# A change to a kernel

A Trainium2 kernel in raw Bass. Each change is traced through the code before it is run; then its result is given, and at the end why.

## The inputs

From the reference program:

~~~python
kernel_name = 'mk_xattn_ffn_d4_seqx_r8_f9d2dc'
~~~

The reference program's inputs, by name, type and shape:

~~~text
x: float32 [16, 128, 256]
ctx_2048: float32 [16, 128, 256]
fside_S2_0: float32 [128]
mask_SxS2_bc0: bool [128, 128]
mask_BxS2_bk0: bool [16, 128]
L0_xattn_Wq: float32 [256, 256]
L0_xattn_bq: float32 [256]
L0_xattn_Wk: float32 [64, 256]
L0_xattn_bk: float32 [64]
L0_xattn_Wv: float32 [64, 256]
L0_xattn_bv: float32 [64]
L0_xattn_Wo: float32 [256, 256]
L0_xattn_bo: float32 [256]
L0_ffn_w_gate: float32 [1024, 256]
L0_ffn_w_up: float32 [1024, 256]
L0_ffn_w_down: float32 [256, 1024]
L1_xattn_k: float32 [16, 256]
L1_ffn_w_norm: float32 [256]
L1_ffn_w_router: float32 [256, 32]
L1_ffn_w_gate: float32 [32, 256, 176]
L1_ffn_w_up: float32 [32, 256, 176]
L1_ffn_w_down: float32 [32, 176, 256]
L1_ffn_sw_gate: float32 [256, 704]
L1_ffn_sw_up: float32 [256, 704]
L1_ffn_sw_down: float32 [704, 256]
L1_ffn_w_shared_gate: float32 [256, 1]
L2_xattn_Wq: float32 [256, 256]
L2_xattn_Wk: float32 [64, 256]
L2_xattn_Wv: float32 [64, 256]
L2_xattn_Wfc: float32 [256, 256]
L2_xattn_bfc: float32 [256]
L2_ffn_Wr: float32 [16, 256]
L2_ffn_bias: float32 [16]
L2_ffn_Wg: float32 [16, 256, 128]
L2_ffn_Wu: float32 [16, 256, 128]
L2_ffn_Wd: float32 [16, 128, 256]
L2_ffn_sWg: float32 [256, 128]
L2_ffn_sWu: float32 [256, 128]
L2_ffn_sWd: float32 [128, 256]
L3_ffn_gate_kernel: float32 [256, 8]
L3_ffn_wi_0: float32 [8, 256, 256]
L3_ffn_wi_1: float32 [8, 256, 256]
L3_ffn_wo: float32 [8, 256, 256]
~~~

## The kernel

This version passes the check below. Parts that the changes do not touch are left out, as marked.

~~~python
import itertools
from contextlib import ExitStack, contextmanager
import numpy as np
import concourse.bass as bass
from concourse import mybir
P = 128
B = 16
T = B * P
D = 256
KC = D // P
H, HD = 32, 8
G = 8
R = H // G
W4 = 4 * P
LN_EPS = 1e-5
NEG = -1e30
F32 = mybir.dt.float32
BF16 = mybir.dt.bfloat16
U8 = mybir.dt.uint8
# ... lines 20 to 68 left out
class Core:
    def __init__(self, nc, ctx, dram):
        self.nc, self.ctx, self.dram = nc, ctx, dram
# ... lines 72 to 77 left out
        self.rows = nc.dram_tensor("expert_rows", (T, D), F32, kind="Internal").ap()
        self.results = nc.dram_tensor("expert_results", (MAX_SLOTS, D), F32, kind="Internal").ap()
        self.ffn_in = [ctx.enter_context(nc.semaphore(f"ffn_in{n}")) for n in range(3)]
        self.had_in = ctx.enter_context(nc.semaphore("had_in"))
        self.k_rows = nc.dram_tensor("k_rows", (B, G * HD, P), F32, kind="Internal").ap()
        self.xin_in = [ctx.enter_context(nc.semaphore(f"xin_in{r}")) for r in range(2 * RING)]
        self.gathered = [ctx.enter_context(nc.semaphore(f"gathered{r}")) for r in range(RING)]
        self.result_out = [ctx.enter_context(nc.semaphore(f"result_out{r}")) for r in range(RING)]
        self.n_xin_in, self.n_gathered = [0] * 2 * RING, [0] * RING
        self.n_result_out = 0
        self.cleared = ctx.enter_context(nc.semaphore("results_cleared"))
        self.conv_in = ctx.enter_context(nc.semaphore("conv_in"))
        self.x_out = ctx.enter_context(nc.semaphore("x_out"))
        self.experts_in = {n: ctx.enter_context(nc.semaphore(f"{n}_experts_in")) for n in ("l2f", "l3f")}
# ... lines 92 to 94 left out
        self.head_of_row = self.sb("head_of_row", [P, R])
        self.odd_head_of_row = self.sb("odd_head_of_row", [P, 2])
        self.early = ctx.enter_context(ExitStack())
# ... lines 98 to 102 left out
        self.w_all = self.sb("w_all", [P, P, 6], F32, self.early)
        self.w_mean, self.w_scale = (self.sb(n, [P, 3], F32, self.early) for n in ("w_mean", "w_scale"))
        self.w_sums = nc.dram_tensor("weight_sums", (P, 6), F32, kind="Internal").ap()
        self.sums_out, self.sums_in = (ctx.enter_context(nc.semaphore(n)) for n in ("sums_out", "sums_in"))
        self.ctxT = self.sb("ctxT_all", [P, KC, B, P], F32, self.early)
# ... lines 108 to 113 stand in the diff
        return (ctx or self.ctx).enter_context(self.nc.psum_tensor(name, shape, dt))
    def sem(self, name, ctx):
        s = ctx.enter_context(self.nc.semaphore(name))
        self.stage_sems.append(s.num)
        return s
    @contextmanager
    def stage(self):
        self.stage_sems = []
        with ExitStack() as st:
            yield st
        nums = sorted(self.stage_sems)
        first = nums[0]
        for n, following in zip(nums, nums[1:] + [-1]):
            if following != n + 1:
                self.nc.gpsimd.sem_clear(range(first, n + 1))
                first = following
    def xt(self, b):
        return self.x[:, bass.ds(b * D, D)]
def keep_busy(pe, core, out, n):
    for _ in range(n):
        pe.matmul(out[:, 0:W4].rearrange("p (r k) -> p r k", r=4), core.identb[:, :],
                  core.identb[:, :].unsqueeze(1).broadcast_to([P, 4, P]), start=True, stop=True)
# ... lines 136 to 145 left out
def normalise(dve, core, out, b):
    return dve.tensor_scalar(out, core.xt(b), core.stats[:, bass.ds(b, 1), 0], core.rstd[:, bass.ds(b, 1)],
                             ALU.subtract, ALU.mult)
def load_inputs(core):
    nc, dram = core.nc, core.dram
# ... lines 151 to 164 stand in the diff
            pool.memset(core.ident[:, :], 0.0).then_inc(const, 1)
            pool.memset(core.identb[:, :], 0.0).then_inc(const, 1)
            pool.wait_ge(const, 3)
            for m in (core.ident, core.identb):
                pool.affine_select(out=m[:, :], in_=m[:, :], compare_op=ALU.not_equal, fill=1.0, base=0,
                                   pattern=[[-1, P]], channel_multiplier=1).then_inc(const, 1)
            pool.memset(band[:, :, :], 1.0).then_inc(const, 1)
            pool.wait_ge(const, 6)
            pool.affine_select(out=band[:, :, :].rearrange("p g r -> p (g r)"), in_=band[:, :, :].rearrange("p g r -> p (g r)"), compare_op=ALU.is_ge, fill=0.0, base=0,
                               pattern=[[-HD, P // HD]], channel_multiplier=1).then_inc(const, 1)
# ... lines 175 to 180 stand in the diff
            dve.tensor_reduce(core.head_of_row[:, :], core.ident[:, :].rearrange("p (n r) -> p r n", r=R), AX.X, ALU.add)
            dve.tensor_reduce(core.odd_head_of_row[:, :], band[:, :, :].rearrange("p g (odd two) -> p odd g two", two=2),
                              AX.XY, ALU.add)
            dve.tensor_copy(core.same_block[:, :].rearrange("p (h i) -> p h i", i=HD),
# ... lines 185 to 191 stand in the diff
                row_stats(dve, core, b)
            finish_stats(dve, core)
def load_ahead(core, sp, b):
    if b < 3:
        for half in range(2):
            sp.dma_start(core.ffn_raw[b][:, half * FF:half * FF + FF],
                         core.dram[("l0f_wg", "l0f_wu", "l0f_wd")[b]][:, half * FF:half * FF + FF]).then_inc(core.ffn_in[b], 16)
    elif b == 3:
        sp.dma_start(core.had[:, :], core.dram["had"]).then_inc(core.had_in, 16)
        sp.dma_start(core.skip[:, :], core.dram["skip"].rearrange("(p a) -> p a", a=1)).then_inc(core.conv_in, 16)
    elif b < 4 + KC:
        sp.dma_start(core.ctxT[:, b - 4, :, :], core.dram["ctxT"][:, :, b - 4, :].rearrange("b p t -> p b t"))\
          .then_inc(core.conv_in, 16)
    elif b < 8:
        part = slice((b - 6) * 8, (b - 6) * 8 + 8)
        sp.dma_start(core.taps[:, part, :], core.dram["l1a_taps"][:, part, :]).then_inc(core.conv_in, 16)
def hold_experts(core, name, ctx):
    E, FE = EXPERTS[name]
    FCH = min(FE, P)
    core.experts[name] = (core.sb(f"{name}_w_gu_all", [P, E * KC * 2 * FE], F32, ctx),
                          core.sb(f"{name}_w_d_all", [FCH, E * (FE // FCH) * D], F32, ctx))
def load_experts(core, sp, name):
    w_gu_all, w_d_all = core.experts[name]
    E = EXPERTS[name][0]
    for buf, key in ((w_gu_all, "w_gu"), (w_d_all, "w_d")):
        sp.dma_start(buf[:, :].rearrange("p (e n) -> p e n", e=E), core.dram[f"{name}_{key}"]
                     .rearrange("e p c n -> p e (c n)")).then_inc(core.experts_in[name], 16)
V_STEP = P + 16
def gqa_attention(core, name, w, masked):
# ... lines 221 to 228 stand in the diff
        bias_o = sb("bias_o", [P, D])
        if masked:
            bias_q, bias_kv = sb("bias_q", [P, KC]), sb("bias_kv", [P, 1])
            pad_u8, pair_u8 = sb("pad_u8", [P, T], U8), sb("pair_u8", [P, P], U8)
            pad_neg, pair_neg = sb("pad_neg", [P, T], BF16), sb("pair_neg", [P, P], BF16)
            mask = [sb(f"mask{u}", [P, P], BF16) for u in range(2)]
        ctxT = [sb(f"ctxT{u}", [P, KC, P]) for u in range(2)]
# ... lines 236 to 239 left out
        k_head = [sb(f"k_head{u}", [P, KC, R, P]) for u in range(2)]
        v_aug = [sb(f"v_aug{u}", [P, KC * V_STEP]) for u in range(2)]
        neg_max = sb("neg_max", [P, 4, R])
        prob = [sb(f"prob{s}", [P, W4]) for s in range(8)]
        probT = [sb(f"probT{s}", [P, W4]) for s in range(8)]
        o_sb = sb("o_sb", [P, W4])
# ... lines 246 to 249 left out
        ps_s = [core.ps(f"{name}_ps_s{s}", [P, W4], F32, st) for s in range(4)]
        ps_t = [core.ps(f"{name}_ps_t{s}", [P, W4], F32, st) for s in range(2)]
        ps_o = core.ps(f"{name}_ps_o", [P, W4], F32, st)
        ps_io = core.ps(f"{name}_ps_io", [P, W4], F32, st)
        (w_in, const_done, mask_done, xn_done, xnT_put, xnT_done, q_put, q_done, kv_put, kv_done, k_out,
         k_spread, v_put, v_done, s_put, max_done, exp_done, t_put, t_done_v, t_done_a, pv_put, o_done, r_put, attn_done,
         a_put, a_done, y_put, y_read, rstd_done) = (sem(n) for n in (
             "w_in", "const_done", "mask_done", "xn_done", "xnT_put", "xnT_done", "q_put", "q_done",
             "kv_put", "kv_done", "k_out", "k_spread", "v_put", "v_done", "s_put", "max_done", "exp_done", "t_put",
# ... lines 259 to 265 stand in the diff
        by_act = () if masked else ((0, 3), (1, 1))
        def copies(b, c, j):
            to = [n for n in itertools.product(range(2), range(4)) if n <= (c, j)]
            on_act = sum(n in by_act for n in to)
            return b * (8 - len(by_act)) + len(to) - on_act, b * len(by_act) + on_act
# ... lines 271 to 279 left out
        def _(sp):
            def load_ctx(b, u):
                sp.dma_start(ctxT[u][:, :, :], dram["ctxT"][bass.ds(b, 1)].rearrange("a p c t -> p (a c) t"))\
                  .then_inc(ctx_in[u], 16)
            def keep_k(b, u):
                sp.wait_ge(kv_done, b + 1)
                sp.dma_start(core.k_rows[bass.ds(b, 1)].rearrange("a g t -> (a g) t"), kvT[u][G * HD:P, :])\
                  .then_inc(k_out, 16)
            def load_k(b, u):
                sp.wait_ge(k_out, b * 16 + 16)
                if after(b, 2):
                    sp.wait_ge(k_spread, b * 2 - 2)
                for c in range(KC):
                    rows = core.k_rows[bass.ds(b, 1), c * 32:c * 32 + 32, :].rearrange("a g t -> (a g) t")
                    sp.dma_start(kT[u][:, c, :], rows.unsqueeze(1).broadcast_to([32, R, P])).then_inc(k_in[u], 16)
            def turn(b, u):
                keep_k(b, u)
# ... lines 297 to 313 stand in the diff
            for b in range(B):
# ... lines 315 to 321 stand in the diff
                                 core.w_sums.rearrange("q n -> (q n)").partition_broadcast(P)).then_inc(core.sums_in, 16)
                load_ahead(core, sp, b)
        @block.gpsimd
        def _(pool):
            all_rstd(pool, core, rstd_done)
            for u in range(2):
                pool.memset(v_aug[u][:, :], 0.0).then_inc(const_done, 1)
# ... lines 329 to 339 stand in the diff
                if masked:
                    pool.tensor_tensor(mask[u][:, :], pair_neg[:, :], pad_neg[:, bass.ds(b * P, P)], ALU.add)\
                        .then_inc(mask_done, 1)
                pool.wait_ge(k_in[u], (b - u) * 16 + 32)
                for c in range(KC):
                    pool.tensor_tensor(k_head[u][:, c, :, :],
                                       kT[u][:, c:c + 1, :].broadcast_to([P, R, P]),
                                       core.head_of_row[:, :].unsqueeze(2).broadcast_to([P, R, P]), ALU.mult)\
                        .then_inc(k_spread, 1)
            def quantise(step):
# ... lines 350 to 353 left out
                pool.drain()
                if part == 0:
                    pool.tensor_scalar(raw, raw, core.w_scale[:, n:n + 1], MAGIC, ALU.mult, ALU.add)
                elif part == 1:
                    pool.tensor_scalar(raw, raw, MAGIC + 1.0, MAGIC - 1.0, ALU.min, ALU.max)
# ... lines 359 to 365 stand in the diff
                            quantise(step)
            else:
                over_tiles(pool, spread)
        @block.vector
        def _(dve):
# ... lines 371 to 386 left out
            def find_max(b, c, j):
                n = b * G + 4 * c + j
                dve.wait_ge(s_put, n + 1)
                dve.tensor_reduce(neg_max[:, j, :], ps_s[j][:, :].rearrange("p (r k) -> p r k", r=R),
                                  AX.X, ALU.max, negate=True).then_inc(max_done, 1)
            def copy_probT(b, c, j):
                if (c, j) in by_act:
                    return
                dve.wait_ge(t_put, b * G + 4 * c + j + 1)
# ... lines 396 to 398 left out
            def weigh(b, u):
# ... lines 400 to 403 left out
                dve.tensor_tensor(attn[u][:, :].rearrange("p (h d) -> p h d", h=H), o[:, :, 0:HD],
                                  recip[:, :].unsqueeze(2).broadcast_to([P, H, HD]), ALU.mult).then_inc(attn_done, 1)
# ... lines 406 to 410 left out
            def take_y(b):
                dve.wait_ge(y_put, b + 1)
                dve.tensor_tensor(y_sb[:, :], ps_io[:, D:2 * D], bias_o[:, :], ALU.add).then_inc(y_read, 1)
# ... lines 414 to 460 left out
            dve.wait_ge(w_in, 16 * n_loads)
# ... lines 462 to 478 left out
        def _(act):
            def copy_xnT(b):
                if after(b, 1):
                    act.wait_ge(kv_put, b + 1)
# ... lines 483 to 487 left out
            def copy_kv(b, u):
                act.wait_ge(kv_put, b + 1)
                if after(b, 2):
                    act.wait_ge(k_out, b * 16 - 16)
                    act.wait_ge(v_put, b - 1)
                if masked:
                    act.activation(kvT[u][:, :], ps_io[:, D:D + P], ACT.Identity, bias=bias_kv[:, :]).then_inc(kv_done, 1)
                else:
                    act.activation(kvT[u][:, :], ps_io[:, D:D + P], ACT.Copy).then_inc(kv_done, 1)
            def copy_q(b, u):
                act.wait_ge(q_put, b + 1)
                if after(b, 2):
                    act.wait_ge(s_put, b * G - G)
                for c in range(KC):
                    src = ps_io[:, D + c * P:D + c * P + P]
                    if masked:
                        act.activation(qT[u][:, c, :], src, ACT.Identity, bias=bias_q[:, c:c + 1]).then_inc(q_done, 1)
                    else:
                        act.activation(qT[u][:, c, :], src, ACT.Copy).then_inc(q_done, 1)
            def copy_v(b, u):
# ... lines 508 to 510 left out
                act.activation(v_places(u)[:, :, :, 0:HD],
                               ps_io[:, 0:G * HD].rearrange("p (c j d) -> p c j d", c=KC, j=4), ACT.Copy).then_inc(v_done, 1)
            def exps(b, c):
                for j in range(4):
# ... lines 515 to 518 left out
                    for r in range(R):
                        last = act.activation(prob[4 * c + j][:, r * P:r * P + P], ps_s[j][:, r * P:r * P + P], ACT.Exp,
                                              bias=neg_max[:, j, r:r + 1])
                    last.then_inc(exp_done, 1)
            def copy_probT(b, c, j):
                if (c, j) not in by_act:
                    return
                act.wait_ge(t_put, b * G + 4 * c + j + 1)
# ... lines 527 to 534 left out
            def batch(b, u):
# ... lines 536 to 542 left out
                if after(b, 1):
                    copy_o(b - 1)
                if ahead(b, 2):
                    copy_xnT(b + 2)
                    copy_kv(b + 2, u)
# ... lines 548 to 554 stand in the diff
            copy_kv(1, 1)
            over_tiles(act, batch, lead=4)
            copy_probT(B - 1, 1, 1)
            copy_o(B - 1)
        @block.tensor
        def _(pe):
            def turn_xn(b):
# ... lines 562 to 568 left out
                else:
                    pe.wait_ge(kv_done, 1)
# ... lines 571 to 573 left out
            def project_kv(b, u):
                pe.wait_ge(ctx_in[u], (b - u) * 8 + 16)
                for c in range(KC):
                    last = pe.matmul(ps_io[:, D:D + P], wkv[:, c, :], ctxT[u][:, c, :], start=(c == 0), stop=(c == KC - 1))
                last.then_inc(kv_put, 1)
            def turn_v(b, u):
                pe.wait_ge(kv_done, min(b + 2, B) if isinstance(b, int) else b + 2)
# ... lines 581 to 590 left out
            def masks(b, c, u, j):
                if not masked:
                    return
                if c == 0 and j == 0:
                    pe.wait_ge(mask_done, b + 1)
                if c or after(b, 1):
                    pe.wait_ge(exp_done, b * G + 4 * c + j - 3)
                pe.matmul(ps_s[j][:, :].rearrange("p (r k) -> p r k", r=R), core.identb[:, :],
                          mask[u][:, :].unsqueeze(1).broadcast_to([P, R, P]), start=True, stop=False)
            def scores(b, c, u):
                pe.wait_ge(k_spread, b * 2 + c + 1)
                pe.wait_ge(q_done, b * 2 + c + 1)
                for j in range(4):
                    rows = slice(32 * j, 32 * j + 32)
                    if not masked and (c or after(b, 1)):
                        pe.wait_ge(exp_done, b * G + 4 * c + j - 3)
                    pe.matmul(ps_s[j][:, :], qT[u][rows, c, :], k_head[u][rows, c, :, :].rearrange("p r k -> p (r k)"),
                              start=not masked, stop=True).then_inc(s_put, 1)
            def turn_prob(b, c, j):
                pe.wait_ge(exp_done, b * G + 4 * c + j + 1)
# ... lines 611 to 647 left out
            def project_out(b):
                pe.wait_ge(a_done, b + 1)
                pe.wait_ge(kv_done, min(b + 5, B) if isinstance(b, int) else b + 5)
# ... lines 651 to 653 left out
            def batch(b, u):
# ... lines 655 to 681 left out
                if ahead(b, 2):
                    turn_xn(b + 2)
                    project_kv(b + 2, u)
# ... lines 685 to 689 left out
                if ahead(b, 1):
                    masks(b + 1, 0, 1 - u, 2)
                turn_prob(b, 0, 2)
                turn_prob(b, 0, 3)
# ... lines 694 to 700 stand in the diff
            project_kv(1, 1)
            for j in range(4):
                masks(0, 0, 0, j)
            over_tiles(pe, batch, lead=4)
# ... lines 705 to 717 left out
def channel_attention(core, name):
    nc, dram = core.nc, core.dram
    CH, CD = 8, 16
    with core.stage() as st:
        def sb(n, shape, dt=F32):
            return core.sb(f"{name}_{n}", shape, dt, st)
        def sem(n):
            return core.sem(f"{name}_{n}", st)
        ctxT = [sb(f"ctxT{u}", [P, KC, P]) for u in range(2)]
        ctx = [sb(f"ctx{u}", [P, D]) for u in range(2)]
# ... lines 728 to 740 left out
        (const_done, xn_done, q_spread, v_done, s_put, max_done, exp_done, t_put, t_done_v, t_done_a, pv_put, o_done,
         r_put, attn_done, a_put, x_done) = (sem(n) for n in (
             "const_done", "xn_done", "q_spread", "v_done", "s_put", "max_done", "exp_done", "t_put",
             "t_done_v", "t_done_a", "pv_put", "o_done", "r_put", "attn_done", "a_put", "x_done"))
        ctx_in = [sem(f"ctx_in{u}") for u in range(2)]
        rstd_done = sem("rstd_done")
        block = st.enter_context(nc.Block())
        def ctx_loaded(eng, b, u):
            eng.wait_ge(ctx_in[u], (b - u) * 16 + 32)
        @block.sync
        def _(sp):
            def load_ctx(b, u):
                sp.dma_start(ctxT[u][:, :, :], dram["ctxT"][bass.ds(b, 1)].rearrange("a p c t -> p (a c) t"))\
                  .then_inc(ctx_in[u], 16)
                sp.dma_start(ctx[u][:, :], dram["ctx"][bass.ds(b, 1)].rearrange("a p d -> p (a d)"))\
                  .then_inc(ctx_in[u], 16)
            load_ctx(0, 0)
            load_ctx(1, 1)
            with sp.Fori(0, (B - 2) // 2) as i:
                for u in range(2):
                    sp.wait_ge(s_put, i * (2 * CH) + (u + 1) * CH)
                    sp.wait_ge(v_done, i * 2 + u + 1)
                    load_ctx(i * 2 + u + 2, u)
            load_experts(core, sp, "l3f")
        @block.gpsimd
        def _(pool):
            all_rstd(pool, core, rstd_done)
            for u in range(2):
                pool.memset(v_aug[u][:, :, :, :], 0.0).then_inc(const_done, 1)
            pool.wait_ge(const_done, 2)
            for u in range(2):
                pool.memset(v_aug[u][:, :, :, CD], 1.0).then_inc(const_done, 1)
            def spread(b, u):
                pool.wait_ge(xn_done, b + 1)
                if after(b, 2):
                    pool.wait_ge(s_put, b * CH - CH)
                pool.tensor_tensor(q_head[u][:, :, :], xn[u][:, :].unsqueeze(1).broadcast_to([P, 2, D]),
                                   core.odd_head_of_row[:, :].unsqueeze(2).broadcast_to([P, 2, D]), ALU.mult)\
                    .then_inc(q_spread, 1)
            over_tiles(pool, spread)
        @block.vector
        def _(dve):
# ... lines 783 to 795 left out
            def weigh(b, u, c):
# ... lines 797 to 803 left out
                dve.tensor_tensor(out[:, :, :, c, :], o[:, :, :, 0:CD],
                                  recip[:, :, :].unsqueeze(3).broadcast_to([P, 2, 4, CD]), ALU.mult).then_inc(attn_done, 1)
# ... lines 806 to 844 left out
        def _(act):
# ... lines 846 to 851 left out
            def exps(b, c, j):
# ... lines 853 to 856 left out
                for m in range(2):
                    last = act.activation(prob[4 * c + j][:, m * D:m * D + D], ps_s[j][:, m * D:m * D + D], ACT.Exp,
                                          bias=neg_max[:, j, m:m + 1])
# ... lines 860 to 893 left out
        def _(pe):
            def scores(b, c, u):
# ... lines 896 to 898 left out
                for m in range(2):
                    for j in range(4):
                        rows = slice(32 * j, 32 * j + 32)
# ... lines 902 to 973 left out
def hadamard_ffn(core, name):
    nc, dram = core.nc, core.dram
    with core.stage() as st:
        def sb(n, shape, dt=F32):
            return core.sb(f"{name}_{n}", shape, dt, st)
        def sem(n):
            return core.sem(f"{name}_{n}", st)
        wq, w_mean = core.w_int, core.w_mean
# ... lines 982 to 1008 left out
        (const_done, xq_done, deq_done, xqT_put, xqT_done, gate_put,
         up_put, silu_done, prod_done, mixed_done, mixT_put, mixT_done, had_put, b_scale, round_done, hq_done,
         hqT_put, hqT_done, y_put, x_done) = (sem(n) for n in (
# ... lines 1012 to 1014 left out
        rstd_done = sem("rstd_done")
        zeroed = sem("zeroed")
        block = st.enter_context(nc.Block())
        @block.sync
        def _(sp):
            sp.wait_ge(zeroed, 1)
            sp.dma_start(core.results[:, :].rearrange("(n p) d -> p n d", p=P),
                         core.zeros[:, :].unsqueeze(1).broadcast_to([P, 4 * B + 1, D])).then_inc(core.cleared, 16)
        @block.gpsimd
        def _(pool):
            all_rstd(pool, core, rstd_done)
            pool.memset(core.zeros[:, :], 0.0).then_inc(zeroed, 1)
            pool.memset(magic[:, :], MAGIC).then_inc(const_done, 1)
            def butterflies(t, u):
                pool.wait_ge(prod_done, t + 1)
                if after(t, 2):
                    pool.wait_ge(mixT_put, t - 1)
                for n, (src, dst) in enumerate(((prod[u], fly), (fly, prod[u]), (prod[u], mixed[u]))):
                    v, o = (m[:, :].rearrange("p (a two c) -> p a two c", two=2, c=P << n) for m in (src, dst))
                    if n:
                        pool.drain()
                    pool.tensor_tensor(o[:, :, 0, :], v[:, :, 0, :], v[:, :, 1, :], ALU.add)
                    last = pool.tensor_tensor(o[:, :, 1, :], v[:, :, 0, :], v[:, :, 1, :], ALU.subtract)
                last.then_inc(mixed_done, 1)
            over_tiles(pool, butterflies)
# ... lines 1040 to 1105 left out
        def _(act):
# ... lines 1107 to 1117 left out
            def copy_mixedT(t, half):
# ... lines 1119 to 1121 left out
                act.activation(mixedT[:, half * W4:half * W4 + W4], ps_t[:, :], ACT.Copy).then_inc(mixT_done, 1)
# ... lines 1123 to 1128 left out
            def copy_hqT(t, half):
# ... lines 1130 to 1132 left out
                act.activation(hqT[:, half * W4:half * W4 + W4], ps_hqT, ACT.Copy).then_inc(hqT_done, 1)
# ... lines 1134 to 1238 left out
def gated_long_conv(core, name):
    nc, dram = core.nc, core.dram
    NH, N8 = 16, 8
    COLS = B * N8 * N8
    with core.stage() as st:
        def sb(n, shape, dt=F32, c=st):
            return core.sb(f"{name}_{n}", shape, dt, c)
        def sem(n):
            return core.sem(f"{name}_{n}", st)
        ctxT, taps = core.ctxT, core.taps
        vT = sb("vT", [P, KC, B, P])
        outT = sb("outT", [P, KC, B, P])
        (xn_done, xnT_put, xnT_done, kv_done, tap_done, y_put, z_done, fold_done, gated, sum_put, skipped,
         out_put, x_done) = (sem(n) for n in (
             "xn_done", "xnT_put", "xnT_done", "kv_done", "tap_done", "y_put", "z_done", "fold_done",
             "gated", "sum_put", "skipped", "out_put", "x_done"))
        ctx_in = [sem(f"ctx_in{r}") for r in range(RING)]
        rstd_done, shift_done, weighed = (sem(n) for n in ("rstd_done", "shift_done", "weighed"))
        with ExitStack() as ph:
            xn = [sb(f"xn{u}", [P, D], F32, ph) for u in range(2)]
            ctx = [sb(f"ctx{r}", [P, D], F32, ph) for r in range(RING)]
# ... lines 1260 to 1262 left out
            ps = [core.ps(f"{name}_ps_x{u}", [P, W4], F32, ph) for u in range(2)]
# ... lines 1264 to 1266 left out
            def _(sp):
                def load(b, r):
                    if after(b, RING):
                        sp.wait_ge(weighed, b - (RING - 1))
                    sp.dma_start(ctx[r][:, :], dram["ctx"][bass.ds(b, 1)].rearrange("a p d -> p (a d)"))\
                      .then_inc(ctx_in[r], 16)
                over_ring(sp, load, B, RING)
            @block.gpsimd
            def _(pool):
                all_rstd(pool, core, rstd_done)
                def add_skip(b, u):
                    pool.wait_ge(weighed, b + 1)
                    pool.tensor_tensor(core.xt(b), core.xt(b), skip_row[u][:, :], ALU.add).then_inc(skipped, 1)
                over_tiles(pool, add_skip)
            @block.vector
            def _(dve):
# ... lines 1283 to 1286 left out
                def gate(b, r):
                    u = r % 2
                    dve.wait_ge(xn_done, b + 1)
                    dve.wait_ge(ctx_in[r], (b - r) * (16 // RING) + 16)
                    if after(b, 2):
                        dve.wait_ge(sum_put, b - 1)
                    dve.scalar_tensor_tensor(out=part[u][:, :], in0=xn[u][:, :], scalar=core.skip[:, :],
                                             in1=ctx[r][:, :], op0=ALU.mult, op1=ALU.mult).then_inc(gated, 1)
# ... lines 1295 to 1308 left out
            def _(act):
                def norm(b):
                    u = b % 2
                    if b >= 2:
                        act.wait_ge(gated, b - 1)
                        act.wait_ge(xnT_put, b - 1)
                    act.activation(xn[u][:, :], core.xt(b), ACT.Identity, bias=shift[:, b:b + 1],
                                   scale=core.rstd[:, b:b + 1]).then_inc(xn_done, 1)
                def copy_xnT(b):
                    act.wait_ge(xnT_put, b + 1)
                    act.activation(vT[:, :, b, :], ps[b % 2][:, 0:D].rearrange("p (c t) -> p c t", c=KC), ACT.Copy)\
                        .then_inc(xnT_done, 1)
                act.wait_ge(shift_done, 1)
                norm(0)
                norm(1)
                for b in range(B):
                    copy_xnT(b)
                    if b + 2 < B:
                        norm(b + 2)
            @block.tensor
            def _(pe):
                def turn(b, u):
                    pe.wait_ge(xn_done, b + 1)
                    if after(b, 2):
                        pe.wait_ge(xnT_done, b - 1)
                    for c in range(KC):
                        last = pe.transpose(ps[u][:, c * P:c * P + P], xn[u][:, c * P:c * P + P], core.ident[:, :])
                    last.then_inc(xnT_put, 1)
                def sum_blocks(b, u):
                    pe.wait_ge(gated, b + 1)
                    if after(b, 2):
                        pe.wait_ge(weighed, b - 1)
                    pe.matmul(ps_sum[u][:, 0:D], core.same_block[:, :], part[u][:, :], start=True, stop=True)\
                      .then_inc(sum_put, 1)
                def tile(b, u):
                    turn(b, u)
                    sum_blocks(b, u)
                over_tiles(pe, tile)
        with ExitStack() as ph:
# ... lines 1348 to 1350 left out
            ps = [[core.ps(f"{name}_ps_y{u}{c}", [P, COLS], F32, ph) for c in range(KC)] for u in range(2)]
            block = ph.enter_context(nc.Block())
            @block.gpsimd
            def _(pool):
                pool.wait_ge(core.conv_in, 16 * (KC + 3))
                def outer(h, u):
                    for c in range(KC):
                        i_rows = vT[:, c, :, bass.ds(h * N8, N8)].unsqueeze(2).broadcast_to([P, B, N8, N8])
                        j_rows = ctxT[:, c, :, bass.ds(h * N8, N8)].unsqueeze(3).broadcast_to([P, B, N8, N8])
                        if c == 0 and after(h, 2):
                            pool.wait_ge(y_put, h * 2 - 2)
                        pool.tensor_tensor(kv[u][:, c, :].rearrange("p (b j i) -> p b j i", b=B, i=N8),
                                           i_rows, j_rows, ALU.mult).then_inc(kv_done, 1)
                over_tiles(pool, outer, NH)
            @block.scalar
            def _(act):
                act.wait_ge(core.conv_in, 16 * (KC + 3))
                def stage(h, u):
                    if after(h, 2):
                        act.wait_ge(y_put, h * 2 - 2)
                    act.activation(tap[u][:, :], taps[:, bass.ds(h, 1), :].rearrange("p a l -> p (a l)"), ACT.Copy)\
                        .then_inc(tap_done, 1)
                over_tiles(act, stage, NH)
            @block.tensor
            def _(pe):
                def conv(h, u):
                    pe.wait_ge(tap_done, h + 1)
                    for c in range(KC):
                        pe.wait_ge(kv_done, h * 2 + c + 1)
                        if after(h, 2):
                            pe.wait_ge(z_done, h * 2 - 3 + c)
                        for n in range(2):
                            cols = slice(n * W4, n * W4 + W4)
                            for m in range(c + 1):
                                last = pe.matmul(ps[u][c][:, cols], tap[u][:, (c - m) * P:(c - m) * P + P],
                                                 kv[u][:, m, cols], start=(m == 0), stop=(m == c))
                        last.then_inc(y_put, 1)
                over_tiles(pe, conv, NH)
            @block.vector
            def _(dve):
                dve.wait_ge(core.conv_in, 16 * (KC + 3))
                def gate(h, u):
                    for c in range(KC):
                        dve.wait_ge(y_put, h * 2 + c + 1)
                        x1 = ctxT[:, c, :, bass.ds(h * N8, N8)].unsqueeze(2).broadcast_to([P, B, N8, N8])
                        if after(h, 1):
                            dve.wait_ge(fold_done, h * 2 - 1 + c)
                        dve.tensor_tensor(z[c][:, :].rearrange("p (b j i) -> p b j i", b=B, i=N8),
                                          ps[u][c][:, :].rearrange("p (b j i) -> p b j i", b=B, i=N8), x1, ALU.mult)\
                           .then_inc(z_done, 1)
                    for c in range(KC):
                        dve.wait_ge(z_done, h * 2 + c + 1)
                        dve.tensor_reduce(outT[:, c, :, bass.ds(h * N8, N8)],
                                          z[c][:, :].rearrange("p (b j i) -> p b j i", b=B, i=N8), AX.X, ALU.add)\
                           .then_inc(fold_done, 1)
                over_tiles(dve, gate, NH)
        with ExitStack() as ph:
            ps = [core.ps(f"{name}_ps_o{u}", [P, W4], F32, ph) for u in range(2)]
            block = ph.enter_context(nc.Block())
            @block.vector
            def _(dve):
                for b in range(B):
                    dve.wait_ge(out_put, b + 1)
                    dve.tensor_tensor(core.xt(b), core.xt(b), ps[b % 2][:, 0:D], ALU.add).then_inc(x_done, 1)
                    dve.drain()
                    row_stats(dve, core, b)
                finish_stats(dve, core)
            @block.tensor
            def _(pe):
                for b in range(B):
                    if b >= 2:
                        pe.wait_ge(x_done, b - 1)
                    for c in range(KC):
                        last = pe.transpose(ps[b % 2][:, c * P:c * P + P], outT[:, c, b, :], core.ident[:, :])
                    last.then_inc(out_put, 1)
LAG = 6
def moe_ffn(core, name, E, K, FE, capacity=None, shared=0, rms=False, biased=False, renorm=False, top_softmax=False,
            final=False):
    nc, dram = core.nc, core.dram
# ... lines 1430 to 1438 left out
    with core.stage() as st:
        def sb(n, shape, dt=F32):
            return core.sb(f"{name}_{n}", shape, dt, st)
        def sem(n):
            return core.sem(f"{name}_{n}", st)
        rows = sb("rows", [P, B, D])
# ... lines 1445 to 1455 left out
        before, onesb = sb("before", [P, P], BF16), sb("onesb", [P, P], BF16)
# ... lines 1457 to 1490 left out
        if biased:
            bias = sb("bias", [P, E])
# ... lines 1493 to 1509 left out
        (w_in, sw_in, const_done, row_done, xT_put, xT_done,
         l_put, l_done, max_done, e_done, chosen_done, place_put, counted, owner_done, tile_marked, row_scaled, pair_marked, time_marked, row_marked, tokens_put, tokens_done, from_done, to_done, gate_e,
         sg_put, s_silu, s_early_mul, s_mul, sd_put, sd_done, in_turned, in_copied, gu_put, e_silu, e_mul, h_turned,
         h_copied, yd_put, y_copied, added) = (sem(n) for n in (
# ... lines 1514 to 1519 left out
        row_out = sem("row_out")
        gu_in, down_in = ([sem(f"{n}{r}") for r in range(RING)] for n in ("gu_in", "down_in"))
        y_out = [sem(f"y_out{r}") for r in range(RING)]
# ... lines 1523 to 1531 left out
        got_in = [sem(f"got_in{r}") for r in range(NG)] if push else core.gathered
# ... lines 1533 to 1535 left out
        n_loads = 1 + rms + biased
        results = core.results[0:(B * K + 1 if push else NT) * P, :]
        n_const = 7 if capacity else 8
        rstd_done, normed, rescaled = (sem(n) for n in ("rstd_done", "normed", "rescaled"))
        block = st.enter_context(nc.Block())
# ... lines 1541 to 1553 left out
        def _(sp):
            sp.dma_start(router[:, :, :], dram[f"{name}_router"]).then_inc(w_in, 16)
            if biased:
                sp.dma_start(bias[:, :], dram[f"{name}_bias"].partition_broadcast(P)).then_inc(w_in, 16)
            if rms:
                sp.dma_start(norm_w[:, :], dram[f"{name}_norm_w"].partition_broadcast(P)).then_inc(w_in, 16)
            if shared:
                sp.dma_start(sw_g[:, :, :], dram[f"{name}_sw_g"]).then_inc(sw_in, 16)
                sp.dma_start(sw_u[:, :, :], dram[f"{name}_sw_u"]).then_inc(sw_in, 16)
# ... lines 1563 to 1586 left out
            for n in range(B // 4):
                sp.wait_ge(row_done, 4 * n + 4)
                sp.dma_start(core.rows[4 * n * P:4 * (n + 1) * P, :].rearrange("(t p) d -> p t d", p=P),
                             rows[:, 4 * n:4 * n + 4, :]).then_inc(row_out, 16)
# ... lines 1591 to 1685 left out
        def _(dve):
# ... lines 1687 to 1691 left out
            dve.wait_ge(w_in, 16 * n_loads)
# ... lines 1693 to 1699 left out
            def keep_logits(t):
                dve.wait_ge(l_put, t + 1)
                if biased:
                    dve.tensor_tensor(logit[:, t, :], ps_r[t % 2][:, 0:NL], bias[:, :], ALU.add).then_inc(l_done, 1)
# ... lines 1704 to 1784 left out
            with nc.allow_low_precision(reason="whole numbers under 256"):
                dve.tensor_tensor(marks[:, :, :], tile_no[:, :].unsqueeze(1).broadcast_to([P, B * K, NT]),
                                  slot_tile[:, :, :].rearrange("p t k -> p (t k)").unsqueeze(2)
                                  .broadcast_to([P, B * K, NT]), ALU.is_equal).then_inc(tile_marked, 1)
# ... lines 1789 to 2028 left out
        def _(pe):
# ... lines 2030 to 2068 left out
            pe.wait_ge(w_in, 16 * n_loads)
# ... lines 2070 to 2186 left out
STAGES = {
# ... lines 2188 to 2193 left out
    "L0A": lambda core: gqa_attention(core, "l0a", dict(
        wq="l0a_wq", wkv="l0a_wkv", wo="l0a_wo", bq="l0a_bq", bkv="l0a_bkv", bo="l0a_bo"), True),
    "L2A": lambda core: gqa_attention(core, "l2a", dict(
        wq="l2a_wq", wkv="l2a_wkv", wo="l2a_wo", bo="l2a_bo"), False),
}
HOLDS = {"L2A": "l2f", "L3A": "l3f"}
def build(nc, dram, out, stages):
    with ExitStack() as ctx:
        core = Core(nc, ctx, dram)
        core.out = out
        load_inputs(core)
        for s in stages:
            if s == "L1F":
                core.early.close()
            if s in HOLDS:
# ... lines 2209 to 2214 stand in the diff
    def chunks(w, p=P):
        w = np.asarray(w)
        return w.reshape(w.shape[0] // p, p, -1).transpose(1, 0, 2)
    def head_rows(w, order):
        w = np.asarray(w)
        return w.reshape(KC, 4, R, HD, -1).transpose(*order, 4).reshape(w.shape)
    in_group, by_head = (0, 1, 3, 2), (2, 1, 0, 3)
    ctx = np.asarray(a["ctx_2048"])
    o = {
        "x": a["x"],
        "ctx": ctx,
        "ctxT": ctx.reshape(B, P, KC, P).transpose(0, 3, 2, 1),
        "pair_mask": np.asarray(a["mask_SxS2_bc0"]),
        "pad_mask": np.asarray(a["mask_BxS2_bk0"]).reshape(T),
    }
    for s, n in (("l0a", "L0_xattn_"), ("l2a", "L2_xattn_")):
        o[f"{s}_wq"] = chunks(head_rows(a[n + "Wq"], in_group).T)
        o[f"{s}_wkv"] = chunks(np.concatenate([np.asarray(a[n + "Wv"]), np.asarray(a[n + "Wk"])]).T)
    o["l0f_wg"] = chunks(np.asarray(a["L0_ffn_w_gate"]).T).reshape(P, -1)
    o["l0f_wu"] = chunks(np.asarray(a["L0_ffn_w_up"]).T).reshape(P, -1)
    o["l0f_wd"] = chunks(np.asarray(a["L0_ffn_w_down"]).T).reshape(P, -1)
    had = np.ones((1, 1), np.float32)
    while had.shape[0] < P:
# ... lines 2238 to 2266 left out
def kernel(**inputs):
# ... lines 2268 to 2272 left out
    dram = {k[3:]: nc.dram_tensor(k, v.shape, mybir.dt.from_np(v.dtype), kind="ExternalInput").ap()
# ... lines 2274 to 2277 left out
~~~

## The check

Each version is built for the chip and then run in the instruction-level simulator with its race detector on. The run must end, and the outputs must be finite and agree with the reference within bounds. A version can fail by a data race, a semaphore race, a deadlock, NaN or inf, wrong values, a read of memory that it has not written, or a refusal by the build. The simulator fills memory that was never written with NaN and refuses most reads of bytes that still belong to an earlier tile.

## Change 1, to the kernel above

~~~diff
--- before.py
+++ after.py
@@ -108,6 +108,14 @@
         self.taps = self.sb("taps", [P, 16, D], F32, self.early)
         self.skip = self.sb("skip", [P, 1], F32, self.early)
         self.same_block = self.sb("same_block", [P, P], F32, self.early)
+        self.first = ctx.enter_context(ExitStack())
+        self.first_sb = {n: self.sb(f"l0a_{n}", shape, dt, self.first) for n, shape, dt in (
+            ("wq", [P, KC, D], F32), ("wkv", [P, KC, P], F32), ("wo", [P, KC, D], F32), ("bias_o", [P, D], F32),
+            ("bias_q", [P, KC], F32), ("bias_kv", [P, 1], F32), ("pair_u8", [P, P], U8), ("pad_u8", [P, T], U8),
+            ("pair_neg", [P, P], BF16), ("pad_neg", [P, T], BF16), ("mask0", [P, P], BF16), ("ctxT0", [P, KC, P], F32),
+            ("ctxT1", [P, KC, P], F32), ("kvT0", [P, P], F32), ("kT0", [P, KC, P], F32), ("k_head0", [P, KC, R, P], F32))}
+        self.first_sem = {n: ctx.enter_context(nc.semaphore(f"l0a_{n}")) for n in (
+            "w_in", "kv_in", "ctx_in0", "ctx_in1", "kv_put", "kv_done", "k_out", "k_in0", "mask_done", "k_spread")}
     def sb(self, name, shape, dt=F32, ctx=None):
         return (ctx or self.ctx).enter_context(self.nc.sbuf_tensor(name, shape, dt))
     def ps(self, name, shape, dt=F32, ctx=None):
@@ -151,14 +159,46 @@
     with core.stage() as st:
         const = core.sem("load_const", st)
         x_in = [core.sem(f"x_in{n}", st) for n in range(B // X_PART)]
+        head_done = core.sem("head_done", st)
         band = core.sb("load_band", [P, 4, R], F32, st)
+        ps_kv = core.ps("load_ps_kv", [P, W4], F32, st)
+        a, s = core.first_sb, core.first_sem
         block = st.enter_context(nc.Block())
         @block.sync
         def _(sp):
+            for u in range(2):
+                sp.dma_start(a[f"ctxT{u}"][:, :, :], dram["ctxT"][u]).then_inc(s[f"ctx_in{u}"], 16)
+                if u == 0:
+                    sp.dma_start(a["wkv"][:, :, :], dram["l0a_wkv"]).then_inc(s["kv_in"], 16)
+                    sp.dma_start(a["bias_kv"][:, :], dram["l0a_bkv"]).then_inc(s["kv_in"], 16)
+                    sp.dma_start(a["pair_u8"][:, :], dram["pair_mask"]).then_inc(s["w_in"], 16)
+                    sp.dma_start(a["pad_u8"][:, :], dram["pad_mask"].partition_broadcast(P)).then_inc(s["w_in"], 16)
             for n in range(B // X_PART):
                 tiles = slice(n * X_PART, (n + 1) * X_PART)
                 sp.dma_start(core.x[:, n * X_PART * D:(n + 1) * X_PART * D].rearrange("p (b d) -> p b d", b=X_PART),
                              dram["x"][tiles].rearrange("b p d -> p b d")).then_inc(x_in[n], 16)
+                if n == 0:
+                    sp.dma_start(a["wq"][:, :, :], dram["l0a_wq"]).then_inc(s["w_in"], 16)
+                    sp.dma_start(a["bias_q"][:, :], dram["l0a_bq"]).then_inc(s["w_in"], 16)
+            sp.dma_start(a["wo"][:, :, :], dram["l0a_wo"]).then_inc(s["w_in"], 16)
+            sp.dma_start(a["bias_o"][:, :], dram["l0a_bo"].partition_broadcast(P)).then_inc(s["w_in"], 16)
+        @block.tensor
+        def _(pe):
+            pe.wait_ge(s["kv_in"], 32)
+            pe.wait_ge(s["ctx_in0"], 16)
+            for c in range(KC):
+                last = pe.matmul(ps_kv[:, 0:P], a["wkv"][:, c, :], a["ctxT0"][:, c, :], start=(c == 0), stop=(c == KC - 1))
+            last.then_inc(s["kv_put"], 1)
+        @block.scalar
+        def _(act):
+            act.wait_ge(s["kv_put"], 1)
+            act.activation(a["kvT0"][:, :], ps_kv[:, 0:P], ACT.Identity, bias=a["bias_kv"][:, :]).then_inc(s["kv_done"], 1)
+            act.wait_ge(s["kv_done"], 1)
+            act.dma_start(core.k_rows[0], a["kvT0"][G * HD:P, :]).then_inc(s["k_out"], 16)
+            act.wait_ge(s["k_out"], 16)
+            for c in range(KC):
+                act.dma_start(a["kT0"][:, c, :], core.k_rows[0, c * 32:c * 32 + 32, :].unsqueeze(1).broadcast_to([32, R, P]))\
+                   .then_inc(s["k_in0"], 16)
         @block.gpsimd
         def _(pool):
             pool.memset(core.minus_half[:, :], -0.5).then_inc(const, 1)
@@ -175,6 +215,17 @@
             pool.wait_ge(const, 7)
             pool.affine_select(out=band[:, :, :].rearrange("p g r -> p (g r)"), in_=band[:, :, :].rearrange("p g r -> p (g r)"), compare_op=ALU.is_ge, fill=0.0, base=HD - 1,
                                pattern=[[HD, P // HD]], channel_multiplier=-1).then_inc(const, 1)
+            pool.wait_ge(s["w_in"], 32)
+            pool.tensor_scalar(a["pair_neg"][:, :], a["pair_u8"][:, :], NEG, 1.0, ALU.mult, ALU.mult)
+            pool.tensor_scalar(a["pad_neg"][:, :], a["pad_u8"][:, :], NEG, 1.0, ALU.mult, ALU.mult)
+            pool.drain()
+            pool.tensor_tensor(a["mask0"][:, :], a["pair_neg"][:, :], a["pad_neg"][:, 0:P], ALU.add).then_inc(s["mask_done"], 1)
+            pool.wait_ge(head_done, 1)
+            pool.wait_ge(s["k_in0"], 32)
+            for c in range(KC):
+                pool.tensor_tensor(a["k_head0"][:, c, :, :], a["kT0"][:, c:c + 1, :].broadcast_to([P, R, P]),
+                                   core.head_of_row[:, :].unsqueeze(2).broadcast_to([P, R, P]), ALU.mult)\
+                    .then_inc(s["k_spread"], 1)
         @block.vector
         def _(dve):
             dve.wait_ge(const, 8)
@@ -185,7 +236,8 @@
                             band[:, :, :].rearrange("p g r -> p (g r)").unsqueeze(2).broadcast_to([P, P // HD, HD]))
             dve.drain()
             for rows, width in ((core.head_of_row, HD), (core.odd_head_of_row, 16)):
-                dve.tensor_scalar(rows[:, :], rows[:, :], width ** -0.5, None, ALU.mult)
+                last = dve.tensor_scalar(rows[:, :], rows[:, :], width ** -0.5, None, ALU.mult)
+            last.then_inc(head_done, 1)
             for b in range(B):
                 if b % X_PART == 0:
                     dve.wait_ge(x_in[b // X_PART], 16)
@@ -221,8 +273,12 @@
     nc, dram = core.nc, core.dram
     with core.stage() as st:
         def sb(n, shape, dt=F32):
+            if masked and n in core.first_sb:
+                return core.first_sb[n]
             return core.sb(f"{name}_{n}", shape, dt, st)
         def sem(n):
+            if masked and n in core.first_sem:
+                return core.first_sem[n]
             return core.sem(f"{name}_{n}", st)
         wq, wo = (sb(n, [P, KC, D]) for n in ("wq", "wo"))
         wkv = sb("wkv", [P, KC, P])
@@ -259,7 +315,7 @@
              "t_done_v", "t_done_a", "pv_put", "o_done", "r_put", "attn_done", "a_put", "a_done", "y_put", "y_read",
              "rstd_done"))
         ctx_in, k_in = ([sem(f"{n}{u}") for u in range(2)] for n in ("ctx_in", "k_in"))
-        n_loads = 8 if masked else 4
+        n_loads = 6 if masked else 4
         if masked:
             sum_done, scale_done = (sem(n) for n in ("sum_done", "scale_done"))
         block = st.enter_context(nc.Block())
@@ -297,17 +353,12 @@
                 if ahead(b, 2):
                     load_ctx(b + 2, u)
                 load_k(b, u)
-            load_ctx(0, 0)
-            for buf, key in ((wkv, "wkv"), (wq, "wq"), (wo, "wo")):
-                sp.dma_start(buf[:, :, :], dram[w[key]]).then_inc(w_in, 16)
-            sp.dma_start(bias_o[:, :], dram[w["bo"]].partition_broadcast(P)).then_inc(w_in, 16)
-            if masked:
-                sp.dma_start(bias_q[:, :], dram[w["bq"]]).then_inc(w_in, 16)
-                sp.dma_start(bias_kv[:, :], dram[w["bkv"]]).then_inc(w_in, 16)
-                sp.dma_start(pair_u8[:, :], dram["pair_mask"]).then_inc(w_in, 16)
-                sp.dma_start(pad_u8[:, :], dram["pad_mask"].partition_broadcast(P)).then_inc(w_in, 16)
-            load_ctx(1, 1)
             if not masked:
+                load_ctx(0, 0)
+                for buf, key in ((wkv, "wkv"), (wq, "wq"), (wo, "wo")):
+                    sp.dma_start(buf[:, :, :], dram[w[key]]).then_inc(w_in, 16)
+                sp.dma_start(bias_o[:, :], dram[w["bo"]].partition_broadcast(P)).then_inc(w_in, 16)
+                load_ctx(1, 1)
                 over_tiles(sp, turn)
                 load_experts(core, sp, "l2f")
                 return
@@ -315,7 +366,10 @@
                 if b == 7:
                     sp.wait_ge(sum_done, 6)
                     sp.dma_start(core.w_sums[:, :], core.w_sum[:, :]).then_inc(core.sums_out, 16)
-                turn(b, b % 2)
+                if b == 0:
+                    load_ctx(2, 0)
+                else:
+                    turn(b, b % 2)
                 if b == 7:
                     sp.wait_ge(core.sums_out, 16)
                     sp.dma_start(core.w_all[:, :, :].rearrange("p q n -> p (q n)"),
@@ -329,11 +383,6 @@
             pool.wait_ge(const_done, 2)
             for u in range(2):
                 pool.memset(v_places(u)[:, :, :, HD], 1.0).then_inc(const_done, 1)
-            if masked:
-                pool.wait_ge(w_in, 16 * n_loads)
-                pool.tensor_scalar(pair_neg[:, :], pair_u8[:, :], NEG, 1.0, ALU.mult, ALU.mult)
-                pool.tensor_scalar(pad_neg[:, :], pad_u8[:, :], NEG, 1.0, ALU.mult, ALU.mult)
-                pool.drain()
             def spread(b, u):
                 if after(b, 2):
                     pool.wait_ge(s_put, b * G - G)
@@ -359,7 +408,7 @@
                 else:
                     pool.tensor_scalar(core.w_int[n][:, :], raw, -MAGIC, 1.0, ALU.add, ALU.mult)
             if masked:
-                for b in range(B):
+                for b in range(1, B):
                     spread(b, b % 2)
                     for step in range(2 * b - 18, 2 * b - 16):
                         if 0 <= step < 9:
@@ -548,7 +597,8 @@
                 copy_probT(b, 0, 3)
             act.wait_ge(w_in, 16 * n_loads)
             act.wait_ge(const_done, 4)
-            copy_kv(0, 0)
+            if not masked:
+                copy_kv(0, 0)
             copy_xnT(0)
             copy_q(0, 0)
             copy_xnT(1)
@@ -694,7 +744,8 @@
                 if ahead(b, 1):
                     masks(b + 1, 0, 1 - u, 3)
             pe.wait_ge(w_in, 16 * n_loads)
-            project_kv(0, 0)
+            if not masked:
+                project_kv(0, 0)
             turn_xn(0)
             project_q(0)
             turn_xn(1)
@@ -2209,6 +2260,8 @@
                 held = ctx.enter_context(ExitStack())
                 hold_experts(core, HOLDS[s], held)
             STAGES[s](core)
+            if s == "L0A":
+                core.first.close()
             if s in ("L2F", "L3F"):
                 held.close()
 def lay_out(np, a):
~~~

### Trace

**Step 1. Inventory, in diff order.**
- `Core.__init__`: sixteen SBUF tensors in `first_sb`, on a new ExitStack `first`, and ten semaphores in `first_sem` on the whole-kernel context.
- `load_inputs`, sync: loads of ctxT0/1, wkv, bias_kv, pair_u8, pad_u8, wq, bias_q, wo and bias_o join the x loads. They use `ctx_in0/1`, `kv_in` and `w_in`. New semaphore `head_done`, new PSUM bank `ps_kv`.
- `load_inputs`, tensor and scalar: the K/V projection of tile 0, its copy, the DRAM bounce through `k_rows[0]`, and kT0.
- `load_inputs`, gpsimd: pair_neg, pad_neg, mask0, k_head0.
- `load_inputs`, vector: `head_done` after the head scaling.
- `gqa_attention`: `sb` and `sem` return the shared items when masked; `n_loads` goes from 8 to 6.
- sync: the masked initial loads are removed; at b == 0 `load_ctx(2, 0)` runs in place of `turn`.
- gpsimd: mask preparation removed; `spread` starts at 1.
- scalar and tensor: `copy_kv(0, 0)` and `project_kv(0, 0)` only when not masked.
- `build`: `core.first.close()` after L0A.

**Step 2. Allocation and lifetime.** `first` is opened after the `early` tensors and closed after the L0A stage has closed its own. `early` closes at L1F, later. The nesting is therefore last in, first out. The tensors are the same ones that the L0A stage would otherwise hold, so L0A's total barely moves. The load stage adds only `band` and one 2 KiB PSUM bank. `ps_kv` is freed with the load stage.

**Step 3. Are shared semaphores cleared between stages?** `core.sem` appends to `stage_sems`; the first_sem entries are made by `nc.semaphore` directly and returned before `core.sem` is reached. They are never in `nums`, so counts carry from the load stage into L0A. The clear loop splits on gaps: `if following != n + 1`. L2A has `masked` False and makes its own.

**Step 4. Counts carried into L0A.**
- `ctx_in0` is 16 after the load. `load_ctx(2, 0)` takes it to 32; `project_kv(2, 0)` waits for 2·8+16 = 32. For b = 14 the wait is 128, which is eight loads of 16.
- `ctx_in1` is 16; `project_kv(1, 1)` waits for 0·8+16 = 16.
- `kv_put` and `kv_done` are 1. `copy_kv(1, 1)` waits for kv_put 2, supplied by `project_kv(1, 1)`. `keep_k(1)` waits for kv_done 2.
- `k_out` is 16; `load_k(1)` waits for 32, after `keep_k(1)` adds 16.
- `k_in0` is 32. `spread(2, 0)` waits for 2·16+32 = 64.
- `k_spread` is 2, which meets `scores(0, 0)` (1) and `scores(0, 1)` (2). `spread(1)` adds 3 and 4.
- `mask_done` is 1; `masks(0, ...)` waits for 1.
All agree.

**Step 5. Does `load_ctx(2, 0)` overwrite ctxT0 too early?** In the old path `keep_k(0)` waited for kv_done. Here the only reader, the load stage's matmul, precedes ACT's wait on `kv_put`, and the load `Block` ends before L0A's begins. That gap is covered.

**Step 6. The load-stage K chain.** PE waits `kv_in` ≥ 32, the total of two loads, and `ctx_in0` ≥ 16, its only load there. ACT waits `kv_put`, reads `ps_kv` and bias_kv (already landed by the PE wait), and waits `kv_done` before its DMA. It then waits `k_out` ≥ 16 before reading `k_rows[0]`. Row slices c·32..c·32+32 broadcast over R = 4 fill 128 partitions. Pool waits `k_in0` ≥ 32, the total of both kT0 loads. Each of these waits asks for everything outstanding on its semaphore.

**Step 7. head_of_row.** DVE scales head_of_row, then odd_head_of_row, and increments on the second. The VectorE queue is strict FIFO, and Pool waits `head_done` ≥ 1 before reading head_of_row. The increment follows the needed write.

**Step 8. `w_in` in the load stage.** Who can raise it? Sync issues, with no wait anywhere in its body:
- `pair_u8` → +16
- `pad_u8` → +16
- ctxT1, the first x part
- `wq` → +16
- `bias_q` → +16
- the remaining x parts
- `wo` → +16
- `bias_o` → +16

The total is 96. Pool does `pool.wait_ge(s["w_in"], 32)` and then reads `pair_u8` and `pad_u8`. The question is whether 32 means those two loads. The other four DMAs are issued on the same queue without waiting for Pool, so all six may be in flight together. The Trainium skill's DMA page states that completion is not FIFO per issuing engine, and that with two DMAs in flight sharing a semaphore, a threshold meant for the earlier can be filled by the later one's engine completions.

A concrete schedule: `pair_u8` lands fully (16); `pad_u8`, a broadcast load of 2048 bytes to each of 128 partitions, has 10 of 16; `bias_q`, 1 KiB in all, contributes 6 or more, including increments the issuing sequencer may write at once when fewer than 16 engines are used. The value reaches 32 while part of `pad_u8` is stale. Nothing in the printed body closes this.

**Step 9. Do the other waits on printed lines have this shape?** The x parts have one semaphore each (`x_in{n}`). `xin_in` and `conv_in` are either split per buffer or waited for in full. The old L0A code had Pool wait for `16 * n_loads`, all eight loads. `kv_in` was split off in this change, but the two mask loads were left with the weights. So the partial wait is new here. The later `wait_ge(w_in, 16 * n_loads)` = 96 is a full total and is sound.

**Step 10. Remaining places.** The pair_neg and pad_neg writes are followed by `pool.drain()` before mask0. Later Pool readers of pad_neg run after the load Block. Dropping Pool's `w_in` wait in L0A is harmless, since its mask inputs are no longer read there. `turn_xn(0)`'s branch `pe.wait_ge(kv_done, 1)` is met by the carried 1. No cycle appears: sync never waits in the load stage.

**Step 11. Weighing.** The carried counts, lifetimes and K chain hold. The one fault is the wait for 32 on a semaphore that six unordered DMAs raise to 96. It is present in the order of the program whatever the timing, and a detector that checks whether a wait can be met by different increments should report it. The same hole could be reported as a data race on `pad_u8` instead, and it would go unseen if same-queue DMAs were taken as ordered. The forecast is a semaphore race on `w_in`.

Verdict before the run: it fails with a semaphore race (chance of passing: 18 in 100).

### Result

The version failed with a semaphore race.

~~~text
SemaphoreRace: Pool (I-103) waits for semaphore $127 l0a_w_in >= 32, which can be met by SP (I-55) (incremented it to 16), SP (I-56) (incremented it to 32) and also by SP (I-59) (incremented it to 48), SP (I-60) (incremented it to 64): on hardware the wait may pass after either.
~~~

## Trying a fix

Step 8 found this: the message's Pool wait for `l0a_w_in` >= 32 means SP's I-55 and I-56, likely `pair_u8` and `pad_u8`; I-59 and I-60, likely `wq` and `bias_q`, can fill it. The mask loads need a semaphore of their own.

~~~diff
--- before.py
+++ after.py
@@ -161,4 +161,5 @@
         x_in = [core.sem(f"x_in{n}", st) for n in range(B // X_PART)]
         head_done = core.sem("head_done", st)
+        mask_in = core.sem("load_mask_in", st)
         band = core.sb("load_band", [P, 4, R], F32, st)
         ps_kv = core.ps("load_ps_kv", [P, W4], F32, st)
@@ -172,6 +173,6 @@
                     sp.dma_start(a["wkv"][:, :, :], dram["l0a_wkv"]).then_inc(s["kv_in"], 16)
                     sp.dma_start(a["bias_kv"][:, :], dram["l0a_bkv"]).then_inc(s["kv_in"], 16)
-                    sp.dma_start(a["pair_u8"][:, :], dram["pair_mask"]).then_inc(s["w_in"], 16)
-                    sp.dma_start(a["pad_u8"][:, :], dram["pad_mask"].partition_broadcast(P)).then_inc(s["w_in"], 16)
+                    sp.dma_start(a["pair_u8"][:, :], dram["pair_mask"]).then_inc(mask_in, 16)
+                    sp.dma_start(a["pad_u8"][:, :], dram["pad_mask"].partition_broadcast(P)).then_inc(mask_in, 16)
             for n in range(B // X_PART):
                 tiles = slice(n * X_PART, (n + 1) * X_PART)
@@ -216,5 +217,5 @@
             pool.affine_select(out=band[:, :, :].rearrange("p g r -> p (g r)"), in_=band[:, :, :].rearrange("p g r -> p (g r)"), compare_op=ALU.is_ge, fill=0.0, base=HD - 1,
                                pattern=[[HD, P // HD]], channel_multiplier=-1).then_inc(const, 1)
-            pool.wait_ge(s["w_in"], 32)
+            pool.wait_ge(mask_in, 32)
             pool.tensor_scalar(a["pair_neg"][:, :], a["pair_u8"][:, :], NEG, 1.0, ALU.mult, ALU.mult)
             pool.tensor_scalar(a["pad_neg"][:, :], a["pad_u8"][:, :], NEG, 1.0, ALU.mult, ALU.mult)
@@ -316,5 +317,5 @@
              "rstd_done"))
         ctx_in, k_in = ([sem(f"{n}{u}") for u in range(2)] for n in ("ctx_in", "k_in"))
-        n_loads = 6 if masked else 4
+        n_loads = 4
         if masked:
             sum_done, scale_done = (sem(n) for n in ("sum_done", "scale_done"))
~~~

Only the two mask loads raise `load_mask_in`, so 32 is its whole total, reached before the load stage ends and clears it. `w_in` keeps wq, bias_q, wo and bias_o: 64, which `16 * n_loads` now asks for in both layers. A count left at 96 would deadlock, but the printed waits all use `n_loads`. The semaphore is local to the load stage, so later stages gain none. A second fault in the carried counts may still be hidden. Chance of passing: 86 in 100.

The patched version passed the check.

The pass bears out the separate count: the patch cures the fault in the simulator, and the patched version was not run on a chip. It adds no wait and gives up no overlap, only one semaphore, which is local to the load stage. `n_loads = 4` has to go with the moved loads, since `w_in` now ends at 64; no run tested either hunk alone. The printed lines show no other place to mend.

## Why change 1 failed

The deciding rule is on the Trainium skill's DMA page: completion is not FIFO per issuing engine, and two DMAs in flight on one semaphore can pass a wait before the earlier one has landed. The kernel before the change was safe because Pool waited `16 * n_loads` = 128, all eight loads.

A chip could be harmed too: that page reports stale data observed on trn2 from this pattern, and here `pad_neg` and `mask0` could be built from unlanded bytes (not run).

The trace in hindsight. Step 8 decided it: it listed every raiser of `w_in` and asked whether the awaited count could mean only the mask loads. Its schedule recounts: 16 + 10 + 6 = 32, and `bias_q` is 128 × 2 × 4 = 1024 bytes. The carried counts of step 4 recount too.

Step 9 vouches for `xin_in`, whose waits stand on left-out lines, and step 10 reads a `turn_xn` branch whose condition is left out. The result settles step 11's doubt over whether the report would be a semaphore race or a data race, and whether same-queue DMAs count as ordered. The patched version's pass supports steps 2 to 7 in the simulator only.

To carry over. When a wait on a shared DMA semaphore asks for less than the full total, list every DMA that can raise that semaphore while the wait is pending. The count stands for particular loads if every other increment is ordered after the wait, or after the increments that the wait counts.
